# A change to a kernel

A Trainium2 kernel in raw Bass. Each change is traced through the code before it is run; then its result is given, and at the end why.

## The inputs

From the reference program:

~~~python
kernel_name = 'mk_hybrid_d1_jaxref_r8_4eb415'
~~~

The reference program's inputs, by name, type and shape:

~~~text
L0_attn_a_x: float32 [8, 256, 128]
L0_attn_a_gamma: float32 [128]
L0_attn_a_Wq: float32 [128, 1024]
L0_attn_a_Wkv: float32 [128, 128]
L0_attn_a_q_scale: float32 [64]
L0_attn_a_k_scale: float32 [64]
L0_attn_a_null_kv: float32 [2, 2, 64]
L0_attn_a_Wout: float32 [1024, 128]
L0_attn_b_Wq: float32 [128, 128]
L0_attn_b_bq: float32 [128]
L0_attn_b_Wk: float32 [128, 128]
L0_attn_b_bk: float32 [128]
L0_attn_b_Wv: float32 [128, 128]
L0_attn_b_bv: float32 [128]
L0_ffn_gate_w: float32 [8, 128]
L0_ffn_expert_bias: float32 [8]
L0_ffn_w_up: float32 [8, 176, 128]
L0_ffn_w_down: float32 [8, 128, 176]
L0_ffn_shared_w_up: float32 [176, 128]
L0_ffn_shared_w_down: float32 [128, 176]
~~~

## The kernel

This version passes the check below. Parts that the changes do not touch are left out, as marked.

~~~python
from contextlib import ExitStack
import concourse.bass as bass
from concourse import mybir
P = 128
SEQS, SEQ, DIM = 8, 256, 128
TILES = SEQ // P
HEADS, DH = 16, 64
PAIRS = HEADS // 2
NULLS = 2
PREFIX = 64
EXPERTS, HID = 8, 176
REST = HID - P
# ... lines 13 to 18 left out
TAIL = SEQ - KEYS0 - P
# ... lines 20 to 29 left out
SMALL = [("ident", P), ("nullpad", P), ("dsel", PAIRS // 2 * 32), ("ssel", 64), ("bv", P),
         ("qs_row", DH), ("ks_row", DH), ("ebias", TILES * EXPERTS), ("iota", TILES * EXPERTS),
         ("qs", 1), ("ks", 1), ("gamma", 1), ("bq", 1), ("bk", 1)]
# ... lines 33 to 49 left out
    def count(self, per, k):
        if isinstance(self.value, int):
            return max(0, per * self.value + k)
        if (per, k) not in self.held:
            self.held[per, k] = self.eng.snap(self.value * per + k)
        return self.held[per, k]
def hybrid_layer(nc, x_in, small_in, split_in, half_in, wq_in, wout_in, sdn_in, bsel_in, out, phases="AFBG"):
    ctx = ExitStack()
    with ctx:
# ... lines 59 to 92 left out
        s_k_lo = sem("k_lo")
# ... lines 94 to 126 left out
        s_q_taken = sem("q_taken")
        s_qk_scale = sem("qk_scale")
        s_qn = sem("qn")
        s_qss = sem("qss")
# ... lines 131 to 136 left out
        s_rn2 = sem("rn2")
        s_rn2T = sem("rn2T")
# ... lines 139 to 141 left out
        s_s0 = sem("s0")
# ... lines 143 to 177 left out
        bsel = sb("bsel", [P, PAIRS, P], F32R)
# ... lines 179 to 195 left out
        ident = sm("ident")
        dsel = sm("dsel").rearrange("p (r m) -> p r m", r=PAIRS // 2)
        ssel = sm("ssel").rearrange("p (u m) -> p u m", u=2)
# ... lines 199 to 213 left out
        qsq = sb("qsq", [P, PAIRS, SEQ])
        qf = sb("qf", [P, PAIRS, SEQ])
        q2 = sb("q2", [P, 2, PAIRS, 2, SEQ], F32R)
        qss_sb = sb("qss_sb", [P, SEQ])
        nw = sb("nw", [P, 4, TILES, HEADS])
        rn2 = sb("rn2", [P, TILES, P], F32R)
        rn2T = sb("rn2T", [P, SEQ], F32R)
# ... lines 221 to 245 left out
        qT = qsq[:, 0:2, :]
        kT = qsq[:, 2:4, :]
        vb = qsq[:, 4:6, :].rearrange("p a (t d) -> p a t d", t=TILES)
# ... lines 249 to 256 left out
        S1, O, DEN, M0, M1, FIN = banks[2:8]
# ... lines 258 to 299 left out
        def _(pool):
            nc.gpsimd.memset(nT_hi[:].bitcast(F32), 0.0).then_inc(s_zeros, 1)
            nc.gpsimd.memset(nT_lo[:].bitcast(F32), 0.0).then_inc(s_zeros, 1)
            nc.gpsimd.memset(rn2[:].bitcast(F32), 0.0).then_inc(s_zeros, 1)
# ... lines 304 to 309 left out
            def attend(seq, nxt, norm):
                for c in range(PAIRS):
                    buf = c % 4
                    pool.wait_ge(s_exp0, seq.count(PAIRS, c + 1))
                    alone(pool, seq)
                    for lo, n, base, step in ((0, PREFIX, PREFIX + NULLS - 1, 0), (PREFIX, KEYS0 - PREFIX, PREFIX + NULLS, 1)):
                        part = p0[:, buf, :, lo:lo + n]
                        last = nc.gpsimd.affine_select(out=part, in_=part, compare_op=ALU.is_ge, fill=0.0, base=base,
                                                       pattern=[[0, 2], [step, n]], channel_multiplier=-1)
                    last.then_inc(s_masked0, 1)
                    pool.wait_ge(s_exp1, seq.count(PAIRS, c + 1))
                    alone(pool, seq)
                    if c == ENDS:
                        nc.gpsimd.affine_select(out=p2[:], in_=p2[:], compare_op=ALU.is_ge, fill=0.0, base=0,
                                                     pattern=[[0, PAIRS], [0, 2], [1, TAIL]], channel_multiplier=-1).then_inc(s_masked2, 1)
                    part = p1[:, buf, :, 0:P]
                    nc.gpsimd.affine_select(out=part, in_=part, compare_op=ALU.is_ge, fill=0.0, base=0,
# ... lines 327 to 335 stand in the diff
            pool_rstd(pool, first, 2, 2, LN_EPS)
            pool_rstd(pool, first.step(1), 2, 1, LN_EPS)
            k_norm(first)
            pool_rstd(pool, first.step(1), 2, 2, LN_EPS)
            attend(first, True, True)
            with pool.Fori(0, 2) as i:
                for h in range(2):
                    attend(Seq(pool, i * 2 + (1 + h), (1 + h) % 2), True, True)
            attend(Seq(pool, 5, 1), True, True)
            attend(Seq(pool, 6, 0), True, False)
            attend(Seq(pool, 7, 1), False, False)
            def experts_phase(n):
                def norm(seq):
                    pool_rstd(pool, seq, 1, (2 + 2 * n) * SEQS + 1, LN_EPS)
# ... lines 350 to 360 left out
                def body(s, prev, ahead):
                    shared_square(s)
                    if ahead >= 3:
                        norm(s.step(3))
# ... lines 365 to 367 left out
                for d in range(3):
                    norm(first.step(d))
# ... lines 370 to 383 left out
        def _(dve):
            tt = nc.vector.tensor_tensor
            ts = nc.vector.tensor_scalar
            def norm_stats(src, seq, per, k):
                dve.wait_ge(s_ln_stats, seq.count(per, k - 1))
                for t in range(TILES):
                    last = nc.vector.bn_stats(stats[:, t, :], src(t))
# ... lines 391 to 396 left out
            def norm_apply(src, dst, seq, per, k):
                dve.wait_ge(s_ln_rstd, seq.count(per, k))
                for t in range(TILES):
                    last = ts(dst(t), src(t), mv[:, seq.parity, t, 0:1], rstd[:, seq.parity, t:t + 1], ALU.subtract, ALU.mult)
# ... lines 401 to 409 left out
            def norm1(seq):
                norm_stats(x_in_a(seq), seq, 2, 1)
            def norm2(seq):
                dve.wait_ge(s_nT_psum, seq.count(1, -1))
                norm_apply(x_in_a(seq), half_norm(seq, 0), seq, 2, 1)
                dve.wait_ge(s_normed, seq.count(2, 1))
                norm_stats(half_norm(seq, 0), seq, 2, 2)
            def norm3(seq):
                norm_apply(half_norm(seq, 0), half_norm(seq, 1), seq, 2, 2)
            norm1(s0)
            norm2(s0)
            norm3(s0)
# ... lines 422 to 424 left out
            tt(qk_scale[:], sm("qs"), sm("ks"), ALU.mult).then_inc(dve_prep, 1)
# ... lines 426 to 439 left out
            nc.vector.tensor_copy(bsel[:], bsel_w[:]).then_inc(s_bsel_ready, 1)
            dve.wait_ge(s_load_x[1], 16)
            norm1(s0.step(1))
            dve.wait_ge(s_zeros, 4)
            dve.wait_ge(s_qk_scale, 1)
            def nT_low(seq):
                dve.wait_ge(s_nT_hi, seq.count(1, 1))
                dve.wait_ge(s_q_psum, seq.count(4, 0))
                lo = nT_lo[:, NULLS:].rearrange("p (k w) -> p k w", w=GAP)[:, :, 0:SEQ]
                hi = nT_hi[:, NULLS:].bitcast(F32).rearrange("p (k w) -> p k w", w=GAP)[:, :, 0:SEQ]
                tt(lo, M0[:].rearrange("p (k w) -> p k w", k=2), hi, ALU.subtract).then_inc(s_nT_lo, 1)
            def kv_take(seq):
                par = seq.parity
                dve.wait_ge(s_kv_psum, seq.count(1, 1))
                dve.wait_ge(s_summed, seq.count(4, -4))
                nc.vector.tensor_copy(kv[:, par, 1:, :], M1[:, P:3 * P].rearrange("p (a b) -> p a b", a=2))
                tt(kv[:, par, 0, :], M1[:, 0:P], sm("nullpad"), ALU.add).then_inc(s_kv_chain, 1)
                dve.wait_ge(s_kv_chain, seq.count(3, 1))
                k = kv[:, par, :, 0:DH]
                tt(ksq[:], k, k, ALU.mult).then_inc(s_kv_chain, 1)
                dve.wait_ge(s_kv_chain, seq.count(3, 2))
                nc.vector.tensor_reduce(kss[:], ksq[:], AX.X, ALU.add).then_inc(s_kv_chain, 1)
                dve.wait_ge(s_kv_chain, seq.count(3, 3))
                ts(kss[:], kss[:], 1e-24, None, ALU.max).then_inc(s_kss, 1)
            def k_scale(seq):
                dve.wait_ge(s_krn, seq.count(1, 1))
                dve.wait_ge(s_kT_psum, seq.count(1, 0))
                k = kv[:, seq.parity, :, 0:DH].unsqueeze(2).to_broadcast([P, BLOCKS, 2, DH])
                r = krn[:].unsqueeze(2).unsqueeze(3).to_broadcast([P, BLOCKS, 2, DH])
                tt(kn[:].rearrange("p a (b c) -> p a b c", b=2), k, r, ALU.mult).then_inc(s_kn, 1)
            def k_low(seq):
                dve.wait_ge(s_k_hi, seq.count(1, 1))
                par = seq.parity
                tt(k_lo[:, par], M1[:, 0:3 * P].rearrange("p (a b) -> p a b", a=3), k_hi[:, par].bitcast(F32),
# ... lines 474 to 485 stand in the diff
                dve.wait_ge(s_rsqrt_chain, seq.count(13, 1))
                ts(t1.bitcast(I32), s.bitcast(I32), 1, None, ALU.logical_shift_right).then_inc(s_rsqrt_chain, 1)
                dve.wait_ge(s_rsqrt_chain, seq.count(13, 2))
                ts(y.bitcast(I32), t1.bitcast(I32), -1.0, float(0x5F3759DF), ALU.mult, ALU.add).then_inc(s_rsqrt_chain, 1)
                dve.wait_ge(s_rsqrt_chain, seq.count(13, 3))
                for step in range(3):
                    nc.vector.scalar_tensor_tensor(t1, y, -0.5, y, op0=ALU.mult, op1=ALU.mult).then_inc(s_rsqrt_chain, 1)
                    dve.wait_ge(s_rsqrt_chain, seq.count(13, 4 + 3 * step))
                    tt(t1, t1, s, ALU.mult).then_inc(s_rsqrt_chain, 1)
                    dve.wait_ge(s_rsqrt_chain, seq.count(13, 5 + 3 * step))
                    nc.vector.scalar_tensor_tensor(y, t1, 1.5, y, op0=ALU.add, op1=ALU.mult).then_inc(s_rsqrt_chain, 1)
                    dve.wait_ge(s_rsqrt_chain, seq.count(13, 6 + 3 * step))
                nc.vector.tensor_copy(rn2[:, :, 0:HEADS], y).then_inc(s_rsqrt_chain, 1)
# ... lines 499 to 505 stand in the diff
            def q_low(seq, k):
                dve.wait_ge(s_q_hi, seq.count(4, k + 1))
                par, c = seq.parity, slice(2 * k, 2 * k + 2)
                for h in range(2):
                    own, other = slice(DH * h, DH * h + DH), slice(DH - DH * h, 2 * DH - DH * h)
                    last = tt(q2[other, par, c, h, :], qf[own, c, :], q2[own, par, c, h, :].bitcast(F32), ALU.subtract)
                last.then_inc(s_q_lo, 1)
            def den_take(seq):
                dve.wait_ge(s_summed, seq.count(4, 4))
                nc.vector.tensor_copy(den_sb[:], DEN[:, 0:SEQ])
                dve.wait_ge(s_o_sb, seq.count(4, 4))
                o = o_sb[:, seq.parity, :, SEQ - TAIL:SEQ]
                tail = DEN[:, SEQ:SEQ + PAIRS * TAIL].rearrange("p (a b) -> p a b", a=PAIRS)
                tt(o, o, tail, ALU.add).then_inc(s_den_sb, 1)
            def den_invert(seq):
                dve.wait_ge(s_denT_psum, seq.count(1, 1))
                for t in range(TILES):
                    got = FIN[:, t * P:(t + 1) * P].rearrange("p (b h r) -> p b h r", b=2, h=2)[:, :, :, 0:PAIRS // 2]
                    last = nc.vector.reciprocal(rd[:, t].rearrange("p (h r b) -> p b h r", h=2, b=2), got)
                last.then_inc(s_den_chain, 1)
                dve.wait_ge(s_den_chain, seq.count(2, 1))
                nc.vector.tensor_copy(rd2[:, :, 0:HEADS], rd[:]).then_inc(s_den_chain, 1)
                dve.wait_ge(s_den_chain, seq.count(2, 2))
                tt(rd2[:, :, DH:DH + HEADS], rd[:], rd2[:, :, 0:HEADS].bitcast(F32), ALU.subtract).then_inc(s_rd2, 1)
            def o_norm(seq, k):
                dve.wait_ge(s_o_bc, seq.count(4, k + 1))
                o = o_sb[:, seq.parity, 2 * k:2 * k + 2, :]
                tt(o, o, FIN[:].rearrange("p (a b) -> p a b", a=2), ALU.mult).then_inc(s_on, 1)
# ... lines 534 to 581 stand in the diff
            kv_take(s0)
            k_scale(s0)
# ... lines 584 to 591 stand in the diff
            attend(s0, False, True, True)
            with dve.Fori(0, 2) as i:
                for h in range(2):
                    attend(Seq(dve, i * 2 + (1 + h), (1 + h) % 2), True, True, True)
            attend(Seq(dve, 5, 1), True, True, True)
            attend(Seq(dve, 6, 0), True, True, False)
            attend(Seq(dve, 7, 1), True, False, False)
            last = Seq(dve, 7, 1)
            den_take(last)
            den_invert(last)
            for k in range(4):
                o_norm(last, k)
            add_y(last)
            def experts_phase(n):
# ... lines 606 to 614 left out
                def low(seq):
                    s = shifted(seq, n * 2 * SEQS)
                    dve.wait_ge(s_tT_hi, s.count(1, 1))
                    tt(tT_lo[:, seq.parity], M0[:, 0:SEQ], tT_hi[:, seq.parity].bitcast(F32), ALU.subtract).then_inc(s_tT_lo, 1)
# ... lines 619 to 655 left out
                def body(s, prev, ahead):
# ... lines 657 to 664 left out
                    if prev:
# ... lines 666 to 683 left out
            def causal_phase():
                def shifted(seq, by):
                    return Seq(dve, seq.value + by, seq.parity)
                def x_norm(seq):
                    l = shifted(seq, 2 * SEQS)
                    src = lambda t: x_tile(seq, t)
                    norm_stats(src, l, 1, 1 + SEQS)
                    norm_apply(src, lambda t: normed[:, seq.parity, t, :], l, 1, 1 + SEQS)
                def low(seq):
                    s = shifted(seq, SEQS)
                    dve.wait_ge(s_tT_hi, s.count(1, 1))
                    tt(tT_lo[:, seq.parity], M0[:, 0:SEQ], tT_hi[:, seq.parity].bitcast(F32), ALU.subtract).then_inc(s_tT_lo, 1)
                def kv_bias(seq):
                    par = seq.parity
                    dve.wait_ge(s_b_qk, seq.count(1, 1))
                    ts(kT[:, par], M1[:, 0:SEQ], sm("bk"), None, ALU.add).then_inc(s_b_kT, 1)
# ... lines 700 to 719 left out
                def body(s, prev, ahead):
# ... lines 721 to 736 left out
                dve.wait_ge(s_x_done, SEQS)
                experts_phase(0)
            if "B" in phases:
                dve.wait_ge(s_x_done, 2 * SEQS)
                causal_phase()
            if "G" in phases:
                dve.wait_ge(s_x_done, 3 * SEQS)
                experts_phase(1)
        @block.scalar
        def _(act):
            activate = nc.scalar.activation
            def nT_high(seq):
                act.wait_ge(s_nT_psum, seq.count(1, 1))
                act.wait_ge(s_q_psum, seq.count(4, 0))
# ... lines 751 to 757 stand in the diff
                if k == 0:
                    act.wait_ge(s_qss_psum, seq.count(1, 0))
                    act.wait_ge(s_q_lo, seq.count(4, 0))
                activate(qsq[:, pair, :], q, ACT.Square)
                activate(qf[:, pair, :], q, ACT.Copy, scale=qk_scale[:, 0:1]).then_inc(s_q_taken, 1)
            def k_high(seq):
                act.wait_ge(s_kT_psum, seq.count(1, 1))
                act.wait_ge(s_attended, seq.count(PAIRS, -PAIRS))
                nc.scalar.copy(k_hi[:, seq.parity], M1[:, 0:3 * P].rearrange("p (a b) -> p a b", a=3)).then_inc(s_k_hi, 1)
# ... lines 767 to 773 stand in the diff
                for h in range(2):
                    own = slice(DH * h, DH * h + DH)
                    last = nc.scalar.copy(q2[own, par, c, h, :], qf[own, c, :])
                last.then_inc(s_q_hi, 1)
            def rd_take(seq):
                act.wait_ge(s_rd2T_psum, seq.count(1, 1))
                nc.scalar.copy(rd2T[:], FIN[:, SEQ:2 * SEQ]).then_inc(s_rd2T, 1)
            def y_take(seq):
                act.wait_ge(s_yT_psum, seq.count(1, 1))
                nc.scalar.copy(yT_sb[:], FIN[:, 0:SEQ]).then_inc(s_yT, 1)
            def o_take(seq, k):
                act.wait_ge(s_attended, seq.count(PAIRS, 2 * k + 2))
                nc.scalar.copy(o_sb[:, seq.parity, 2 * k:2 * k + 2, :], O[:].rearrange("p (a b) -> p a b", a=2)).then_inc(s_o_sb, 1)
            def attend(seq, prev, nxt):
                n, p = seq.step(1), seq.step(-1)
                for c in range(PAIRS):
                    buf = c % 4
                    act.wait_ge(s_s0, seq.count(PAIRS, c + 1))
                    act.wait_ge(s_summed, seq.count(4, c // 2 - 1))
# ... lines 793 to 804 stand in the diff
                        if c == 1:
                            q_take(n, 0)
                        if c == 2:
# ... lines 808 to 838 stand in the diff
            with act.Fori(0, 2) as i:
                for h in range(2):
                    attend(Seq(act, i * 2 + (1 + h), (1 + h) % 2), True, True)
            attend(Seq(act, 5, 1), True, True)
# ... lines 843 to 848 stand in the diff
                off = n * SEQS
                def shifted(seq, by):
                    return Seq(act, seq.value + by, seq.parity)
                def high(seq):
                    s = shifted(seq, n * 2 * SEQS)
                    act.wait_ge(s_tT_psum, s.count(1, 1))
                    act.wait_ge(s_up, shifted(seq, off).count(7, -13))
                    nc.scalar.copy(tT_hi[:, seq.parity], M0[:, 0:SEQ]).then_inc(s_tT_hi, 1)
                def tanh(seq):
                    s = shifted(seq, off)
                    act.wait_ge(s_logits, s.count(1, 1))
                    act.wait_ge(s_gate_w, s.count(1, 0))
                    activate(th[:], M0[:, SEQ:SEQ + TILES * EXPERTS].rearrange("p (t e) -> p t e", t=TILES), ACT.Tanh,
                                  scale=0.5).then_inc(s_tanh, 1)
                def xsT_take(seq, k):
# ... lines 864 to 867 left out
                    nc.scalar.copy(xsT[:, seq.parity, 4 * k:4 * k + 4, :],
                                   (M1, DEN)[k][:].bitcast(BF16).rearrange("p (e q) -> p e q", e=4)).then_inc(s_xsT, 1)
                def relus(seq, us):
                    s = shifted(seq, off)
                    for u in us:
                        act.wait_ge(s_up, s.count(7, u + 1))
                        src = (S0[0], S0[1], S1, O)[u % 4][:].rearrange("p (a b) -> p a b", a=2)
                        if u:
                            act.wait_ge(s_hq, s.count(6, u - 6))
                            activate(hr[:, 2 * u - 2:2 * u, :], src, ACT.Relu).then_inc(s_relu, 1)
                        else:
                            act.wait_ge(s_sq_shared, s.count(1, 0))
                            activate(sr[:], src, ACT.Relu).then_inc(s_relu, 1)
                def y_take(seq):
                    act.wait_ge(s_down, shifted(seq, off).count(1, 1))
                    nc.scalar.copy(yT_sb[:], FIN[:, 0:SEQ]).then_inc(s_yT, 1)
                def body(s, prev, ahead):
# ... lines 885 to 892 left out
                    if prev:
# ... lines 894 to 904 left out
            def causal_phase():
                def high(seq):
# ... lines 907 to 909 left out
                    nc.scalar.copy(tT_hi[:, seq.parity], M0[:, 0:SEQ]).then_inc(s_tT_hi, 1)
# ... lines 911 to 921 left out
                def probT_take(seq):
                    act.wait_ge(s_b_pT, seq.count(1, 1))
                    act.wait_ge(s_b_z, seq.count(1, 0))
                    nc.scalar.copy(probT[:], DEN[:, 0:3 * P]).then_inc(s_b_probT, 1)
                def body(s, prev, ahead):
# ... lines 927 to 938 left out
                over_sequences(act, body)
            if "F" in phases:
                experts_phase(0)
            if "B" in phases:
                causal_phase()
            if "G" in phases:
                experts_phase(1)
        @block.tensor
        def _(pe):
            def mm(out_, lhsT, rhs, start=True, stop=True):
                return nc.tensor.matmul(out_, lhsT, rhs, start=start, stop=stop, skip_group_check=True)
            def mm3(out_, l_hi, l_lo, r_hi, r_lo, start=True, stop=True):
                mm(out_, l_lo, r_hi, start, False)
                mm(out_, l_hi, r_lo, False, False)
# ... lines 953 to 977 stand in the diff
                    last = mm3(dst[:, j * SEQ:(j + 1) * SEQ], wq_hi[:, c], wq_lo[:, c], nT_hi[:, rows], nT_lo[:, rows])
# ... lines 979 to 1011 stand in the diff
                pe.wait_ge(s_q_lo, seq.count(4, c // 2 + 1))
                mm(S0[c % 2][:], k_lo[:, par, 0, :], q2[:, par, c], True, False)
                mm(S0[c % 2][:], k_hi[:, par, 0, :], q2[:, par, c], False, True).then_inc(s_s0, 1)
            def sims1(seq, c):
                par = seq.parity
                if c:
                    pe.wait_ge(s_exp1, seq.count(PAIRS, c))
                late = q2[:, par, c, :, SEQ - Q1:]
                mm(S1[:, 0:2 * Q1], k_lo[:, par, 1, :], late, True, False)
                last = mm(S1[:, 0:2 * Q1], k_hi[:, par, 1, :], late, False, True)
                if c == ENDS:
                    ends = q2[:, par].rearrange("p c h q -> p (c h) q")[:, :, SEQ - TAIL:]
                    dst = S1[:, 320:320 + HEADS * TAIL]
                    mm(dst, k_lo[:, par, 2, :], ends, True, False)
                    last = mm(dst, k_hi[:, par, 2, :], ends, False, True)
                last.then_inc(s_s1, 1)
            def weigh_pair(seq, c):
# ... lines 1029 to 1033 left out
                for h in range(2):
                    mm(O[DH * h:DH * h + DH, at:at + SEQ], v[:, 0, :], p0[:, c % 4, h, :], True, False)
                pe.wait_ge(s_masked1, seq.count(PAIRS, c + 1))
                for h in range(2):
                    last = mm(O[DH * h:DH * h + DH, at + SEQ - Q1:at + SEQ], v[:, 1, :], p1[:, c % 4, h, :], False, True)
                last.then_inc(s_attended, 1)
            def sum_pairs(seq, r):
# ... lines 1041 to 1044 left out
                for b, h, rows in four:
                    mm(DEN[rows, 0:SEQ], dsel[:, r, :], p0[:, (2 * r + b) % 4, h, :], r == 0, False)
                for b, h, rows in four:
                    last = mm(DEN[rows, SEQ - Q1:SEQ], dsel[:, r, :], p1[:, (2 * r + b) % 4, h, :], False, False)
                if r == PAIRS // 2 - 1:
                    pe.wait_ge(s_masked2, seq.count(1, 1))
                    for row in range(PAIRS // 2):
                        for b, h, rows in four:
                            mm(DEN[rows, SEQ - TAIL:SEQ], dsel[:, row, :], p2[:, 2 * row + b, h, :], False, row == r)
                    for h in range(2):
                        last = mm(DEN[DH * h:DH * h + DH, SEQ:SEQ + PAIRS * TAIL], v[:, 2, :], p2[:, :, h, :])
                last.then_inc(s_summed, 1)
            def transpose_den(seq):
                pe.wait_ge(s_den_sb, seq.count(1, 1))
                for t in range(TILES):
                    last = nc.tensor.transpose(FIN[:, t * P:(t + 1) * P], den_sb[:, t * P:(t + 1) * P], ident)
                last.then_inc(s_denT_psum, 1)
            def transpose_rd(seq):
                pe.wait_ge(s_rd2, seq.count(1, 1))
                for t in range(TILES):
                    last = nc.tensor.transpose(FIN[:, SEQ + t * P:SEQ + (t + 1) * P], rd2[:, t, :].bitcast(F32), ident)
                last.then_inc(s_rd2T_psum, 1)
            def spread_rd(seq, k):
# ... lines 1068 to 1071 left out
                for j in range(2):
                    last = mm(FIN[:, j * SEQ:(j + 1) * SEQ], bsel[:, 2 * k + j, :], rd2T[:])
                last.then_inc(s_o_bc, 1)
            def project_out(seq):
                pe.wait_ge(s_on, seq.count(4, 4))
                for c in range(PAIRS):
                    last = mm(FIN[:, 0:SEQ], wout[:, c, :], o_sb[:, seq.parity, c, :], c == 0, c == PAIRS - 1)
                last.then_inc(s_yT_psum, 1)
            def transpose_y(seq):
                pe.wait_ge(s_yT, seq.count(1, 1))
                for t in range(TILES):
                    last = nc.tensor.transpose(FIN[:, SEQ + t * P:SEQ + (t + 1) * P], yT_sb[:, t * P:(t + 1) * P], ident)
                last.then_inc(s_y_psum, 1)
            def attend(seq, prev, nxt):
                n, p = seq.step(1), seq.step(-1)
                sims0(seq, 0)
                sims1(seq, 0)
                for c in range(PAIRS):
                    if c + 1 < PAIRS:
                        sims0(seq, c + 1)
                    if nxt:
                        if c == 0:
                            transpose_norms(n)
                        if c == 1:
                            project_kv(n)
                            project_q(n, 0)
                        if c == 2:
# ... lines 1099 to 1115 stand in the diff
                        if c == 2:
                            transpose_rd(p)
                        if 3 <= c <= 6:
                            spread_rd(p, c - 3)
                        if c == 7:
                            project_out(p)
                    if c + 1 < PAIRS:
                        sims1(seq, c + 1)
# ... lines 1124 to 1132 stand in the diff
            pe.wait_ge(s_load_small, 16)
            transpose_norms(s0)
            pe.wait_ge(s_split_parts, 1)
            project_kv(s0)
# ... lines 1137 to 1146 stand in the diff
                spread_rn(s0, k)
            attend(s0, False, True)
            pe.wait_ge(s_load_wout, 16)
            with pe.Fori(0, 2) as i:
                for h in range(2):
                    attend(Seq(pe, i * 2 + (1 + h), (1 + h) % 2), True, True)
            attend(Seq(pe, 5, 1), True, True)
            attend(Seq(pe, 6, 0), True, True)
            attend(Seq(pe, 7, 1), True, False)
            last = Seq(pe, 7, 1)
            transpose_den(last)
            transpose_rd(last)
            for k in range(4):
                spread_rd(last, k)
            project_out(last)
            transpose_y(last)
            def transpose_norm(seq, signals_before, ln_before):
                s = Seq(pe, seq.value + signals_before, seq.parity)
                pe.wait_ge(s_normed, Seq(pe, seq.value + ln_before, 0).count(1, 1))
                for t in range(TILES):
                    last = nc.tensor.transpose(M0[:, t * P:(t + 1) * P], normed[:, seq.parity, t, :], ident)
                last.then_inc(s_tT_psum, 1)
            def experts_phase(n):
# ... lines 1170 to 1175 left out
                def gate(seq):
                    s = shifted(seq, n * 2 * SEQS)
                    pe.wait_ge(s_tT_lo, s.count(1, 1))
                    for t in range(TILES):
                        cols = slice(t * P, (t + 1) * P)
                        last = mm3(M0[:, SEQ + t * EXPERTS:SEQ + (t + 1) * EXPERTS], tT_hi[:, seq.parity, cols],
                                   tT_lo[:, seq.parity, cols], hi_of("gate"), lo_of("gate"))
                    last.then_inc(s_logits, 1)
                def transpose_xs(seq, t):
# ... lines 1185 to 1188 left out
                    for k, dst in ((0, M1), (1, DEN)):
                        d = dst[:].bitcast(BF16).rearrange("p (e q) -> p e q", e=4)
# ... lines 1191 to 1199 left out
                def up(seq, us):
                    s = shifted(seq, off)
                    par = seq.parity
                    for u in us:
                        dst = (S0[0], S0[1], S1, O)[u % 4]
# ... lines 1205 to 1207 left out
                        for j in range(2):
                            cols = slice(j * SEQ, (j + 1) * SEQ)
                            if 1 <= u <= 4:
                                e = 2 * u - 2 + j
                                last = mm(dst[:, cols], wup[:, e, :], xsT[:, par, e, :])
                            elif u:
                                for h in range(2):
                                    e = 4 * (u - 5) + 2 * j + h
                                    last = mm(dst[DH * h:DH * h + DH, cols], wup_rest[:, e, :], xsT[:, par, e, :])
                            else:
                                last = mm3(dst[:, cols], sup_hi[:, j, :], sup_lo[:, j, :], tT_hi[:, par], tT_lo[:, par])
                        last.then_inc(s_up, 1)
                def down(seq):
# ... lines 1221 to 1224 left out
                    for u in range(12):
                        mm(FIN[:, 0:SEQ], wdn[:, u, :], hq[:, seq.parity, u, :], u == 0, False)
                    for j in range(2):
                        last = mm(FIN[:, 0:SEQ], sdn[:, j, :], sq2[:, seq.parity, j, :], False, j == 1)
# ... lines 1229 to 1231 left out
                def body(s, prev, ahead):
# ... lines 1233 to 1242 left out
                    if prev:
                        down(s.step(-1))
                    up(s, range(4, 6))
                    if prev:
# ... lines 1247 to 1261 left out
            def causal_phase():
# ... lines 1263 to 1265 left out
                def project(seq):
# ... lines 1267 to 1270 left out
                    for dst, w in ((S0[0], "wqb"), (M1, "wkb")):
                        last = mm3(dst[:, 0:SEQ], hi_of(w), lo_of(w), tT_hi[:, par], tT_lo[:, par])
# ... lines 1273 to 1278 left out
                def scores(seq):
# ... lines 1280 to 1283 left out
                    mm(O[:, 0:P], hf("identb"), hf("maskb"), True, False)
                    mm(O[:, 0:P], qT[:, par, 0:P], kT[:, par, 0:P], False, True)
                    mm(O[:, P:3 * P], qT[:, par, P:], kT[:, par, :], True, False)
                    mm(O[:, 2 * P:3 * P], hf("identb"), hf("maskb"), False, True).then_inc(s_b_s, 1)
                def attend_causal(seq):
# ... lines 1289 to 1291 left out
                    for k in range(3):
                        last = nc.tensor.transpose(DEN[:, k * P:(k + 1) * P], prob[:, par, k * P:(k + 1) * P], ident)
                    last.then_inc(s_b_pT, 1)
                def weigh(seq):
# ... lines 1296 to 1299 left out
                    mm(FIN[:, 0:P], probT[:, 0:P], vb[:, par, 0, :])
                    mm(FIN[:, P:2 * P], probT[:, P:2 * P], vb[:, par, 0, :], True, False)
                    mm(FIN[:, P:2 * P], probT[:, 2 * P:], vb[:, par, 1, :], False, True).then_inc(s_b_z, 1)
                def body(s, prev, ahead):
# ... lines 1304 to 1323 left out
def pack(inputs):
# ... lines 1325 to 1340 left out
    bsel = np.zeros((P, PAIRS, P), np.float32)
    ssel = np.zeros((P, 2, 32), np.float32)
    for c in range(PAIRS):
        for h in range(2):
            for base in (0, DH):
                bsel[base + h * PAIRS + c, c, DH * h:DH * h + DH] = 1
    for u in range(2):
        for h in range(2):
            ssel[DH * h:DH * h + DH, u, 2 * u + h] = 1
    qs, ks = arr("L0_attn_a_q_scale"), arr("L0_attn_a_k_scale")
    small = {
        "ident": np.eye(P, dtype=np.float32),
        "nullpad": rows_to(np.concatenate([nullkv[0], nullkv[1]], axis=1), P),
        "dsel": dsel.reshape(P, -1), "ssel": ssel.reshape(P, -1),
        "bv": row(arr("L0_attn_b_bv")), "qs_row": row(qs), "ks_row": row(ks),
        "ebias": np.tile(row(arr("L0_ffn_expert_bias")), (1, TILES)),
        "iota": np.tile(row(np.arange(EXPERTS, dtype=np.float32)), (1, TILES)),
        "qs": column(np.tile(qs, 2)), "ks": column(np.tile(ks, 2)), "gamma": column(arr("L0_attn_a_gamma")),
# ... lines 1359 to 1381 left out
    return {
# ... lines 1383 to 1387 left out
        "bsel": bsel,
    }
def kernel(**inputs):
# ... lines 1391 to 1398 left out
    got = run_bass_kernel_spmd(nc, [{"in_" + n: a for n, a in arrays.items()}], core_ids=[0])
    return np.asarray(got.results[0]["out"]).reshape(SEQS, SEQ, DIM)
~~~

## The check

Each version is built for the chip and then run in the instruction-level simulator with its race detector on. The run must end, and the outputs must be finite and agree with the reference within bounds. A version can fail by a data race, a semaphore race, a deadlock, NaN or inf, wrong values, a read of memory that it has not written, or a refusal by the build. The simulator fills memory that was never written with NaN and refuses most reads of bytes that still belong to an earlier tile. The race detector takes semaphore waits and drains, with what follows from them, as order. Queue order serves between TensorE's matmuls and transposes, except in the row-tile case below; on another engine it does not order a compute instruction's write after an earlier compute instruction's read, whatever the distance. It also counts as data races, when nothing orders them, two engines on one PSUM bank and 32-partition quadrant, reads included; two matmuls from different row tiles of one tiling mode into one bank and quadrant; and two Pool instructions in which different Q7 cores both read or both write the same 16 partitions, the cores being counted from each operand's start partition. A wait on an engine's compute instruction covers its earlier compute instructions. Most reads of SBUF or PSUM bytes last written under another tensor's name are refused, padding included.

## Change 1, to the kernel above

~~~diff
--- before.py
+++ after.py
@@ -327,9 +327,9 @@
                                                  pattern=[[0, 2], [1, P]], channel_multiplier=-1).then_inc(s_masked1, 1)
                     if nxt and c == 1:
                         k_norm(seq.step(1))
-                    if norm and c == 3:
+                    if norm and c == 2:
                         pool_rstd(pool, seq.step(2), 2, 1, LN_EPS)
-                    if norm and c == 5:
+                    if norm and c == 4:
                         pool_rstd(pool, seq.step(2), 2, 2, LN_EPS)
             first = Seq(pool, 0, 0)
             pool_rstd(pool, first, 2, 1, LN_EPS)
@@ -474,12 +474,12 @@
                         ALU.subtract).then_inc(s_k_lo, 1)
             def q_sums(seq):
                 dve.wait_ge(s_qss_psum, seq.count(1, 1))
-                nc.vector.tensor_copy(qss_sb[:], M1[:, 0:SEQ]).then_inc(s_qss, 1)
+                nc.vector.tensor_copy(qss_sb[:], M0[:, 0:SEQ]).then_inc(s_qss, 1)
             def q_rsqrt(seq):
                 s, y, t1 = nw[:, 0], nw[:, 1], nw[:, 2]
                 dve.wait_ge(s_qssT_psum, seq.count(1, 1))
                 for t in range(TILES):
-                    got = M0[:, t * P:(t + 1) * P].rearrange("p (g r) -> p g r", g=4)[:, :, 0:4]
+                    got = M0[:, SEQ + t * P:SEQ + (t + 1) * P].rearrange("p (g r) -> p g r", g=4)[:, :, 0:4]
                     got = got.rearrange("p g (u h) -> p h u g", u=2)
                     last = ts(s[:, t].rearrange("p (h u g) -> p h u g", h=2, u=2), got, 1e-24, None, ALU.max)
                 last.then_inc(s_rsqrt_chain, 1)
@@ -499,7 +499,7 @@
                 dve.wait_ge(s_rsqrt_chain, seq.count(13, 13))
                 tt(rn2[:, :, DH:DH + HEADS], y, rn2[:, :, 0:HEADS].bitcast(F32), ALU.subtract).then_inc(s_rn2, 1)
             def q_norm(seq, k):
-                src = (M0, M1)[k % 2]
+                src = (M1, M0)[k % 2]
                 dve.wait_ge(s_q_bc, seq.count(4, k + 1))
                 q = qf[:, 2 * k:2 * k + 2, :]
                 tt(q, q, src[:].rearrange("p (a b) -> p a b", a=2), ALU.mult).then_inc(s_qn, 1)
@@ -534,48 +534,45 @@
             def add_y(seq):
                 dve.wait_ge(s_y_psum, seq.count(1, 1))
                 tt(x_of(seq), x_of(seq), FIN[:, SEQ:2 * SEQ].rearrange("p (t d) -> p t d", t=TILES), ALU.add).then_inc(s_x_done, 1)
-            def q_finish(seq, ks):
-                for k in ks:
-                    q_norm(seq, k)
-                for k in ks:
-                    q_low(seq, k)
             def attend(seq, prev, nxt, norm):
                 n, p, far = seq.step(1), seq.step(-1), seq.step(2)
                 for c in range(PAIRS):
-                    if c == 0 and prev:
-                        den_take(p)
-                    if c == 0 and nxt:
-                        nT_low(n)
-                    if c == 1 and nxt:
-                        kv_take(n)
-                    if c == 1 and prev:
+                    if c == 0:
+                        if prev:
+                            den_take(p)
+                        q_low(seq, 2)
+                        q_low(seq, 3)
+                    if nxt:
+                        if c == 0:
+                            nT_low(n)
+                        if c == 1:
+                            kv_take(n)
+                        if c == 2:
+                            k_scale(n)
+                        if c == 3:
+                            q_sums(n)
+                        if c == 4:
+                            q_rsqrt(n)
+                            k_low(n)
+                        if c == 6:
+                            q_norm(n, 0)
+                            q_norm(n, 1)
+                        if c == 7:
+                            q_low(n, 0)
+                            q_low(n, 1)
+                            q_norm(n, 2)
+                            q_norm(n, 3)
+                    if prev and c == 1:
                         den_invert(p)
-                    if c == 2 and nxt:
-                        k_scale(n)
-                    if c == 3 and nxt:
-                        k_low(n)
-                    if c == 3 and norm:
-                        norm1(far)
-                    if c == 3 and prev:
-                        o_norm(p, 0)
-                    if c == 4 and nxt:
-                        q_sums(n)
-                    if c == 4 and prev:
-                        o_norm(p, 1)
-                    if c == 5 and nxt:
-                        q_rsqrt(n)
-                    if c == 5 and norm:
-                        norm2(far)
-                    if c == 5 and prev:
-                        o_norm(p, 2)
-                    if c == 6 and prev:
-                        o_norm(p, 3)
-                    if c == 6 and norm:
-                        norm3(far)
-                    if c == 7 and nxt:
-                        q_finish(n, (0, 1))
-                if nxt:
-                    q_finish(n, (2, 3))
+                    if norm:
+                        if c == 2:
+                            norm1(far)
+                        if c == 4:
+                            norm2(far)
+                        if c == 5:
+                            norm3(far)
+                    if prev and 3 <= c <= 6:
+                        o_norm(p, c - 3)
                 if prev:
                     add_y(p)
             nT_low(s0)
@@ -584,8 +581,10 @@
             k_low(s0)
             q_sums(s0)
             q_rsqrt(s0)
-            q_finish(s0, (0, 1))
-            q_finish(s0, (2, 3))
+            for k in range(4):
+                q_norm(s0, k)
+                if k < 2:
+                    q_low(s0, k)
             norm2(s0.step(1))
             norm3(s0.step(1))
             dve.wait_ge(s_load_x[2], 16 * (SEQS - 2))
@@ -751,7 +750,7 @@
                 hi = nT_hi[:, NULLS:].rearrange("p (k w) -> p k w", w=GAP)[:, :, 0:SEQ]
                 nc.scalar.copy(hi, M0[:].rearrange("p (k w) -> p k w", k=2)).then_inc(s_nT_hi, 1)
             def q_take(seq, k):
-                src = (M0, M1, M0, M0)[k]
+                src = (M0, M1)[k % 2]
                 act.wait_ge(s_q_psum, seq.count(4, k + 1))
                 pair = slice(2 * k, 2 * k + 2)
                 q = src[:].rearrange("p (a b) -> p a b", a=2)
@@ -767,7 +766,7 @@
             def rn_take(seq):
                 act.wait_ge(s_rn2T_psum, seq.count(1, 1))
                 act.wait_ge(s_q_bc, seq.count(4, 0))
-                nc.scalar.copy(rn2T[:], M1[:, 0:SEQ]).then_inc(s_rn2T, 1)
+                nc.scalar.copy(rn2T[:], M0[:, 0:SEQ]).then_inc(s_rn2T, 1)
             def q_high(seq, k):
                 act.wait_ge(s_qn, seq.count(4, k + 1))
                 par, c = seq.parity, slice(2 * k, 2 * k + 2)
@@ -793,12 +792,20 @@
                     activate(p0[:, buf], S0[c % 2][:].rearrange("p (h q) -> p h q", h=2), ACT.Exp, bias=shift[:, 0:1]).then_inc(s_exp0, 1)
                     if c in (2, 4, 6):
                         o_take(seq, c // 2 - 1)
+                    if prev and c == 0:
+                        o_take(p, 3)
+                    if nxt and c == 7:
+                        q_high(n, 0)
+                        q_high(n, 1)
                     act.wait_ge(s_s1, seq.count(PAIRS, c + 1))
                     if c == ENDS:
                         activate(p2[:], S1[:, 320:320 + HEADS * TAIL].rearrange("p (c h q) -> p c h q", c=PAIRS, h=2), ACT.Exp,
                                  bias=shift[:, 0:1])
                     activate(p1[:, buf], S1[:, 0:2 * Q1].rearrange("p (h q) -> p h q", h=2), ACT.Exp,
                                   bias=shift[:, 0:1]).then_inc(s_exp1, 1)
+                    if c == 0:
+                        q_high(seq, 2)
+                        q_high(seq, 3)
                     if nxt:
                         if c == 0:
                             nT_high(n)
@@ -808,31 +815,24 @@
                             q_take(n, 1)
                             q_take(n, 2)
                         if c == 3:
+                            q_take(n, 3)
+                        if c == 4:
                             k_high(n)
-                            q_take(n, 3)
-                        if c == 6:
+                        if c == 5:
                             rn_take(n)
-                        if c == 7:
-                            q_high(n, 0)
-                            q_high(n, 1)
                     if prev and c == 2:
                         rd_take(p)
                     if prev and c == 7:
                         y_take(p)
-                if nxt:
-                    q_high(n, 2)
-                    q_high(n, 3)
-                o_take(seq, 3)
             s0 = Seq(act, 0, 0)
             act.wait_ge(s_zeros, 4)
             nT_high(s0)
             act.wait_ge(s_qk_scale, 1)
-            for k in range(3):
+            for k in range(4):
                 q_take(s0, k)
             k_high(s0)
-            q_take(s0, 3)
             rn_take(s0)
-            for k in range(4):
+            for k in range(2):
                 q_high(s0, k)
             act.wait_ge(s_shift, 1)
             attend(s0, False, True)
@@ -843,6 +843,7 @@
             attend(Seq(act, 6, 0), True, True)
             attend(Seq(act, 7, 1), True, False)
             last = Seq(act, 7, 1)
+            o_take(last, 3)
             rd_take(last)
             y_take(last)
             def experts_phase(n):
@@ -953,25 +954,22 @@
                 return mm(out_, l_hi, r_hi, False, stop)
             def transpose_norms(seq):
                 pe.wait_ge(s_normed, seq.count(2, 2))
-                pe.wait_ge(s_qn, seq.count(4, -1))
+                pe.wait_ge(s_qn, seq.count(4, 0))
                 for t in range(2 * TILES):
                     last = nc.tensor.transpose(M0[:, t * P:(t + 1) * P], normed[:, seq.parity, t, :], ident)
                 last.then_inc(s_nT_psum, 1)
             def project_kv(seq):
                 pe.wait_ge(s_nT_lo, seq.count(1, 1))
-                pe.wait_ge(s_qn, seq.count(4, 0))
                 for b in range(BLOCKS):
                     cols = slice(b * P, (b + 1) * P)
                     last = mm3(M1[:, cols], nT_hi[:, cols], nT_lo[:, cols], hi_of("wkv"), lo_of("wkv"))
                 last.then_inc(s_kv_psum, 1)
             def project_q(seq, k):
-                dst = (M0, M1, M0, M0)[k]
+                dst = (M0, M1)[k % 2]
                 if k == 1:
                     pe.wait_ge(s_kv_chain, seq.count(3, 1))
-                if k == 2:
-                    pe.wait_ge(s_q_taken, seq.count(4, 1))
-                if k == 3:
-                    pe.wait_ge(s_q_taken, seq.count(4, 3))
+                if k >= 2:
+                    pe.wait_ge(s_q_taken, seq.count(4, k - 1))
                 rows = slice(NULLS + GAP, NULLS + GAP + SEQ)
                 for j in range(2):
                     c = slice((2 * k + j) * P, (2 * k + j + 1) * P)
@@ -979,33 +977,34 @@
                 last.then_inc(s_q_psum, 1)
             def transpose_k(seq):
                 pe.wait_ge(s_kn, seq.count(1, 1))
-                pe.wait_ge(s_q_taken, seq.count(4, 2))
+                pe.wait_ge(s_q_taken, seq.count(4, 4))
                 for b in range(BLOCKS):
                     last = nc.tensor.transpose(M1[:, b * P:(b + 1) * P], kn[:, b, :], ident)
                 last.then_inc(s_kT_psum, 1)
             def q_squares(seq):
                 pe.wait_ge(s_q_taken, seq.count(4, 4))
-                pe.wait_ge(s_k_lo, seq.count(1, 1))
                 for c in range(PAIRS):
                     g = c % 4
-                    last = mm(M1[32 * g:32 * g + 32, 0:SEQ], ssel[:, c // 4, :], qsq[:, c, :], c < 4, c >= 4)
+                    last = mm(M0[32 * g:32 * g + 32, 0:SEQ], ssel[:, c // 4, :], qsq[:, c, :], c < 4, c >= 4)
                 last.then_inc(s_qss_psum, 1)
             def transpose_sums(seq):
                 pe.wait_ge(s_qss, seq.count(1, 1))
                 for t in range(TILES):
-                    last = nc.tensor.transpose(M0[:, t * P:(t + 1) * P], qss_sb[:, t * P:(t + 1) * P], ident)
+                    last = nc.tensor.transpose(M0[:, SEQ + t * P:SEQ + (t + 1) * P], qss_sb[:, t * P:(t + 1) * P], ident)
                 last.then_inc(s_qssT_psum, 1)
             def transpose_rn(seq):
                 pe.wait_ge(s_rn2, seq.count(1, 1))
                 for t in range(TILES):
-                    last = nc.tensor.transpose(M1[:, t * P:(t + 1) * P], rn2[:, t, :].bitcast(F32), ident)
+                    last = nc.tensor.transpose(M0[:, t * P:(t + 1) * P], rn2[:, t, :].bitcast(F32), ident)
                 last.then_inc(s_rn2T_psum, 1)
             def spread_rn(seq, k):
                 pe.wait_ge(s_rn2T, seq.count(1, 1))
+                if k == 0:
+                    pe.wait_ge(s_k_lo, seq.count(1, 1))
                 if k >= 2:
                     pe.wait_ge(s_qn, seq.count(4, k - 1))
                 for j in range(2):
-                    last = mm((M0, M1)[k % 2][:, j * SEQ:(j + 1) * SEQ], bsel[:, 2 * k + j, :], rn2T[:])
+                    last = mm((M1, M0)[k % 2][:, j * SEQ:(j + 1) * SEQ], bsel[:, 2 * k + j, :], rn2T[:])
                 last.then_inc(s_q_bc, 1)
             def sims0(seq, c):
                 par = seq.parity
@@ -1099,17 +1098,19 @@
                             project_q(n, 1)
                             project_q(n, 2)
                         if c == 3:
+                            project_q(n, 3)
+                            q_squares(n)
+                        if c == 4:
+                            transpose_sums(n)
                             transpose_k(n)
-                            project_q(n, 3)
-                        if c == 4:
-                            q_squares(n)
                         if c == 5:
-                            transpose_sums(n)
+                            transpose_rn(n)
                         if c == 6:
-                            transpose_rn(n)
-                        if c == 7:
                             spread_rn(n, 0)
                             spread_rn(n, 1)
+                        if c == 7:
+                            spread_rn(n, 2)
+                            spread_rn(n, 3)
                     if prev:
                         if c == 1:
                             transpose_den(p)
@@ -1124,9 +1125,6 @@
                     weigh_pair(seq, c)
                     if c % 2:
                         sum_pairs(seq, c // 2)
-                if nxt:
-                    spread_rn(n, 2)
-                    spread_rn(n, 3)
                 if prev:
                     transpose_y(p)
             s0 = Seq(pe, 0, 0)
@@ -1137,10 +1135,10 @@
             project_q(s0, 0)
             project_q(s0, 1)
             project_q(s0, 2)
-            transpose_k(s0)
             project_q(s0, 3)
             q_squares(s0)
             transpose_sums(s0)
+            transpose_k(s0)
             transpose_rn(s0)
             pe.wait_ge(s_bsel_ready, 1)
             for k in range(4):
~~~

### Trace

1. The hunks, in the diff's order.
   - Pool: `pool_rstd` for the far sequence moves from c == 3, 5 to c == 2, 4.
   - DVE: `q_sums` reads M0[0:256] instead of M1; `q_rsqrt` reads M0[256:512]; `q_norm` sources become (M1, M0).
   - DVE `attend`: `q_finish` is removed and the calls are re-timed; `q_low(seq, 2)` and `q_low(seq, 3)` move to c == 0 of their own sequence.
   - DVE prologue: q_norm 0..3, with q_low only for 0 and 1.
   - ACT: `q_take` uses (M0, M1)[k % 2]; `rn_take` reads M0; `q_high` and `o_take(…, 3)` move; the prologue takes four q parts before `k_high`.
   - PE: `project_q`, `q_squares` and `spread_rn` change banks and waits, `transpose_rn` changes its bank, and `transpose_sums` moves to columns 256 to 511 of M0; `transpose_k` waits s_q_taken 4; call order changes in `attend` and in the prologue.

2. M0 over one sequence. `transpose_norms` now waits `s_qn` count(4, 0), so all four `q_norm` reads of the previous sequence have ended. For n = 1 that is 4. project_q 0 follows s_nT_lo, and project_q 2 waits s_q_taken 4n+1. `q_squares` waits 4n+4, after both ACT reads of M0. `transpose_sums` waits s_qss, after DVE's read. `transpose_rn` waits s_rn2, after `q_rsqrt` has read columns 256 to 511. `spread_rn(1)` follows s_rn2T, after ACT's read. M0 is ordered throughout.

3. M1, with the removed waits. `project_kv` loses its s_qn wait, but `transpose_norms` waits for the same value earlier on PE. project_q 1 waits s_kv_chain 3n+1, after DVE's reads. project_q 3 waits s_q_taken 4n+2, after q_take 1. `q_squares` loses s_k_lo because it no longer writes M1; `spread_rn` with k == 0 takes that wait over before writing M1. k = 2 waits s_qn 4n+1. No two engines meet on M1.

4. Does the M0 accumulation in `q_squares` survive? Each group g writes its own 32 partitions, with start for c < 4 and accumulation for c >= 4. The Trainium skill, on PSUM, states that a first matmul clears bits over the bank and only the quadrants written, so g = 0..3 do not disturb one another. The later transpose into columns 256 to 511 comes after the group has closed and been copied.

5. Could `q_take(n, 0)` overwrite qf before the moved `q_low(seq, 3)` has read it? It waits `s_q_lo` count(4, 0); for n = 1 that is 4, reached by q_low(0, 3). Each q_low also waits its q_high. Both readers are covered.

6. Waits in the prologue, sequence 0. PE's new order is project_q 0, 1, 2, 3, `q_squares(s0)`, `transpose_sums(s0)`, `transpose_k(s0)`, `transpose_rn(s0)`. DVE's order is `kv_take`, `k_scale`, `k_low`, `q_sums`, `q_rsqrt`: the context lines of the hunk still print `k_low(s0)`, `q_sums(s0)`, `q_rsqrt(s0)`. ACT's order is four `q_take`, `k_high`, `rn_take`.

7. These run by hand. PE issues project_q 0 to 3; ACT's four takes bring s_q_taken to 4; `q_squares` brings s_qss_psum to 1. PE then stands at `pe.wait_ge(s_qss, seq.count(1, 1))`, that is s_qss >= 1. The only increment of s_qss printed is in `q_sums`, on DVE.

8. Where is DVE then? `kv_take` passes on s_kv_psum, and `k_scale` passes after Pool's `k_norm(first)`, with s_kT_psum >= 0. Next is `k_low(s0)`, which waits `s_k_hi` >= 1. `q_sums(s0)` stands behind it on the same queue, so s_qss remains 0.

9. Who raises s_k_hi? ACT's `k_high(s0)`, which first waits `s_kT_psum` >= 1. That increment is the last transpose of `transpose_k(s0)`, behind `transpose_sums(s0)` on PE. PE waits for DVE, DVE for ACT, and ACT for PE. Could an earlier loop trip have left a count? This is sequence 0 and the three thresholds are 1, so nothing has raised them. Previously `transpose_k(s0)` stood before project_q 3 and `q_squares`, so the ring was open; the move closes it.

10. Does the steady state share this ring? In `attend`, DVE calls `q_sums(n)` at c == 3 and `q_rsqrt`, then `k_low`, at c == 4. PE has `q_squares` at 3, then `transpose_sums` and `transpose_k` at 4. There q_sums comes before k_low, so the loop order agrees with PE. Only the prologue kept the old DVE order.

11. Remaining moves. `o_take(p, 3)` now follows exp0 of c == 0, the same place that o_take has at c == 2, 4, 6; the waits at the head of `weigh_pair` are left out. `ends` in `sims1` reads all pairs of q2, and the value of ENDS is left out. `norm3` at c == 5 needs Pool's rstd at c == 4, which needs DVE's `norm2` at c == 4; that order is consistent.

12. Weighing. The bank changes hold up. The three-engine ring in the prologue is certain on every schedule, since each queue is in order and no other increment is printed. It is met before the first `attend`, ahead of anything the left-out lines could hide. The forecast is that PE, DVE and ACT stop at s_qss, s_k_hi and s_kT_psum, and the run does not end.

Verdict before the run: it deadlocks (chance of passing: 2 in 100).

### Result

The version deadlocked.

~~~text
DeadlockException: Deadlock detected!
simulate(): machine quiescent with 33 timeline(s) still parked — deadlock:
  core 0 I-107: parked on SemWait { wait: SyncWait { sync_type: semaphore, id: 137, ant_name: Some("ln_stats"), wait_mode: sem_ge_imm, wait_value: Some(4), wait_reg: None }, receive_overhead_ns: 35 }
  core 0 I-2749: parked on SemWait { wait: SyncWait { sync_type: semaphore, id: 128, ant_name: Some("kT_psum"), wait_mode: sem_ge_imm, wait_value: Some(1), wait_reg: None }, receive_overhead_ns: 4 }
  core 0 I-4117: parked on SemWait { wait: SyncWait { sync_type: semaphore, id: 167, ant_name: Some("qss"), wait_mode: sem_ge_imm, wait_value: Some(1), wait_reg: None }, receive_overhead_ns: 29 }
[cut]
~~~

## Trying a fix

Steps 7 to 9 found this ring: I-2749, `kT_psum` >= 1, is ACT in `k_high(s0)`; I-4117, `qss` >= 1, is PE in `transpose_sums(s0)`. I-107, `ln_stats` >= 4, is Pool downstream. The message is cut before DVE's wait. DVE needs the loop's order.

~~~diff
--- before.py
+++ after.py
@@ -579,7 +579,7 @@
             kv_take(s0)
             k_scale(s0)
-            k_low(s0)
             q_sums(s0)
             q_rsqrt(s0)
+            k_low(s0)
             for k in range(4):
                 q_norm(s0, k)
~~~

`q_sums(s0)` now needs only `q_squares(s0)`, so PE passes `transpose_sums(s0)` and reaches `transpose_k(s0)`; `k_high(s0)` and `k_low(s0)` follow. `spread_rn(s0, 0)` still waits for `s_k_lo` before writing M1. No count changes. The printed waits of `attend` form no further ring. The remaining risk is the re-timed loop, never reached before, with the value of `ENDS` and the waits of `weigh_pair` left out. Chance of passing: 85 in 100.

The patched version passed the check.

The run confirms that the ring was the fault and that no second one fails this check behind it; the patched version was not run on a chip. The patch cures, giving up no part of the change. "DVE needs the loop's order" is too strong: `k_low(s0)` only has to follow `q_sums(s0)` and come before `q_norm(s0, 0)`, which waits for `spread_rn(s0, 0)` and so for `s_k_lo`. Calling `transpose_k(s0)` before `transpose_sums(s0)` on PE would also open the ring, untried.

## Why change 1 failed

The deciding rule comes from the code: each queue stops at its own wait, so a call placed behind that wait cannot supply what the wait needs. Before the change, PE's earlier `transpose_k(s0)` let DVE keep `k_low(s0)` ahead of `q_sums(s0)`. A chip would hang too (not run); the Trainium skill's page on hangs lists unsatisfiable semaphore waits as a cause.

The trace in hindsight. The forecast was right, by the cause reported. Steps 7 to 9 decided it by running PE, DVE and ACT to their stopping waits and asking who raises each count. The DVE wait on `s_k_hi` is inferred from the code. Step 10's reading of the loop order, `q_sums` before `k_low`, is borne out by the patched version, which puts the prologue in that order and passes. The bank reasoning of steps 2 to 4 and step 5's reasoning on `qf` are in keeping with that pass, as the repair touches only DVE's order. Step 11 left the `weigh_pair` waits and ENDS open; the pass shows no fault there.

To carry over. When a change reorders calls on any engine, walk the queues of all engines against each other, in a separately written prologue as well as in the steady loop, with each semaphore's threshold and the increments that can reach it.
